# A change to a kernel

A Trainium2 kernel in Tile for eight cores. Each change is traced through the code before it is run; then its result is given, and at the end why.

## The inputs

From the reference program:

~~~python
kernel_name = 'mk_prb_d2_jaxref_r8_932597'
~~~

The reference program's inputs, by name, type and shape, before any split over the cores:

~~~text
L0_attn_x: bfloat16 [2, 1024, 512]
L0_attn_Wq: bfloat16 [512, 512]
L0_attn_bq: bfloat16 [512]
L0_attn_Wk: bfloat16 [512, 16]
L0_attn_bk: bfloat16 [16]
L0_attn_Wv: bfloat16 [512, 16]
L0_attn_bv: bfloat16 [16]
L0_attn_Wo: bfloat16 [512, 512]
L0_attn_bo: bfloat16 [512]
L0_ffn_w_gate_up: bfloat16 [2752, 512]
L0_ffn_w_down: bfloat16 [512, 1376]
L1_attn_Wq: bfloat16 [512, 512]
L1_attn_Wk: bfloat16 [512, 128]
L1_attn_Wv: bfloat16 [512, 128]
L1_attn_Wo: bfloat16 [512, 512]
L1_ffn_W_base: bfloat16 [512, 512]
L1_ffn_b_base: bfloat16 [512]
L1_ffn_W_router: bfloat16 [8, 512]
L1_ffn_lora_A: bfloat16 [8, 16, 512]
L1_ffn_lora_B: bfloat16 [8, 512, 16]
~~~

## The kernel

This version passes the check below.

~~~python
import numpy as np
from concourse import bass, mybir
BF = mybir.dt.bfloat16
F32 = mybir.dt.float32
U32 = mybir.dt.uint32
ACT = mybir.ActivationFunctionType
OP = mybir.AluOpType
EPS = 1e-5
WGU = 4 * 344
WMI = 4 * 81
WDN = 12 * 64
WLB = 64
WTOT = WGU + WMI + WDN + WLB
OM = WGU
OD = WGU + WMI
OL = WGU + WMI + WDN
KV0 = 256 + 34
KV1 = 128 + 136
def input_shard_spec():
    s = ("core_a", "core_b", "hbm")
    return {
        "L0_ffn_w_gate_up": (s, None),
        "L0_ffn_w_down": (s, None),
        "L1_ffn_W_base": (s, None),
        "L1_ffn_W_router": (s, None),
        "L1_ffn_lora_A": (s, None, None),
        "L1_ffn_lora_B": (None, s, None),
    }
def _rope_tables():
    inv = 1.0 / 10000.0 ** (np.arange(0, 16, 2, dtype=np.float32) / np.float32(16))
    ang = np.arange(1024, dtype=np.float32)[:, None] * inv[None, :].astype(np.float32)
    cos, sin = np.cos(ang).astype(np.float32), np.sin(ang).astype(np.float32)
    r = np.arange(128)
    pair = (r % 16) // 2
    c = cos[:, pair].T
    s = sin[:, pair].T * np.where(r % 2 == 0, -1.0, 1.0)[:, None]
    both = np.stack([c, s]).astype(np.float32)
    return np.ascontiguousarray(both.reshape(2, 128, 8, 128).transpose(2, 1, 0, 3))
def _perm():
    p = np.zeros((128, 128), np.float32)
    r = np.arange(128)
    p[r, r ^ 1] = 1.0
    return p
def _core_table():
    t = np.zeros((8, 128, 8), np.float32)
    r = np.arange(128)
    for pid in range(8):
        j = pid % 4
        for k in range(1, 4):
            t[pid, :, k - 1] = 1.0 if (j + k) % 4 > j else 0.0
            t[pid, :, k + 2] = 1.0 - t[pid, 0, k - 1]
        t[pid, :, 6] = (r // 16) % 2 == 0
        t[pid, :, 7] = (r // 16) % 2 == 1
    return t
def kernel(tc, ins, outs):
    nc = tc.nc
    out = outs[0]
    groups = [list(range(8))]
    x = ins["L0_attn_x"][:].rearrange("b n d -> (b n) d")
    from contextlib import ExitStack
    with ExitStack() as es:
        pool = es.enter_context(tc.sbuf_pool(name="main", bufs=1))
        work = es.enter_context(tc.sbuf_pool(name="work", bufs=2))
        ppool = es.enter_context(tc.sbuf_pool(name="probs", bufs=5))
        psS3 = es.enter_context(tc.psum_pool(name="psS3", bufs=1))
        psS2 = es.enter_context(tc.psum_pool(name="psS2", bufs=1))
        psA = es.enter_context(tc.psum_pool(name="psA", bufs=1))
        psM = es.enter_context(tc.psum_pool(name="psM", bufs=2))
        def T(name, shape, dt=BF):
            return pool.tile(list(shape), dt, name=name)
        rope_d = nc.inline_tensor(_rope_tables(), name="rope_tab")
        core_d = nc.inline_tensor(_core_table(), name="core_tab")
        perm_d = nc.inline_tensor(_perm(), name="perm_tab")
        every_kv0 = T("every_kv0", [128, 8, KV0])
        every_w = T("every_w", [128, 8, WTOT])
        every_kv1 = T("every_kv1", [128, 2, 8, KV1])
        every_yB = T("every_yB", [128, 8, 512])
        every_yA = T("every_yA", [128, 2, 8, 256])
        cc = es.enter_context(
            tc.collective(
                replica_groups=groups,
                shared_outs=[every_kv0[:], every_w[:], every_kv1[:], every_yB[:], every_yA[:]],
                sems=7,
            )
        )
        sems = cc.sems
        def bcast(k, dst, src):
            cc.remote_dma_broadcast_einops(dst, src, remote_sem=sems[k], repeat="R p f -> S p R f")
            cc.wait_inc(sems[k], 16, acquire=[dst])
        ps = nc.sync.partition_id()
        offB = nc.sync.snap((ps + (ps & 4)) * 128)
        offA = nc.sync.snap(((ps & 4) * 2 + (7 - (ps & 3))) * 128)
        cB = nc.sync.snap(ps & 3)
        cA = nc.sync.snap(7 - (ps & 3))
        offs = [offB, offA]
        xs = [T("xB", [128, 512]), T("xA", [128, 512])]
        for c in range(2):
            nc.sync.dma_start(out=xs[c][:], in_=x[bass.ds(offs[c], 128), :])
        def ld(name, shape, src, eng=None, dt=BF):
            t = T(name, shape, dt)
            (eng or nc.sync).dma_start(out=t[:], in_=src)
            return t
        def row(name, src, n, eng=None):
            return ld(name, [128, n], src[:].unsqueeze(0).to_broadcast([128, n]), eng)
        wk = ld("wk", [128, 4, 16], ins["L0_attn_Wk"][:].rearrange("(k p) n -> p k n", p=128), nc.scalar)
        bk = row("bk", ins["L0_attn_bk"], 16, nc.scalar)
        wq = ld("wq", [128, 4, 512], ins["L0_attn_Wq"][:].rearrange("(k p) n -> p k n", p=128), nc.scalar)
        wv = ld("wv", [128, 4, 16], ins["L0_attn_Wv"][:].rearrange("(k p) n -> p k n", p=128), nc.scalar)
        bv = row("bv", ins["L0_attn_bv"], 16, nc.scalar)
        bq = row("bq", ins["L0_attn_bq"], 512, nc.scalar)
        ctab = T("ctab", [128, 8], F32)
        nc.sync.dma_start(out=ctab[:], in_=core_d[bass.ds(ps, 1), :, :].rearrange("o p f -> p (o f)"))
        st_gu = T("st_gu", [128, 3, 512])
        gu = ins["L0_ffn_w_gate_up"]
        nc.sync.dma_start(out=st_gu[:, 0:2, :], in_=gu[0:256, :].rearrange("(t p) n -> p t n", p=128))
        nc.sync.dma_start(out=st_gu[0:88, 2, :], in_=gu[256:344, :])
        st_m = T("st_m", [81, 512])
        nc.sync.dma_start(out=st_m[0:64, :], in_=ins["L1_ffn_W_base"][:])
        nc.sync.dma_start(out=st_m[64:80, :], in_=ins["L1_ffn_lora_A"][:].rearrange("e r d -> (e r) d"))
        nc.sync.dma_start(out=st_m[80:81, :], in_=ins["L1_ffn_W_router"][:])
        st_dn = ld("st_dn", [64, 1376], ins["L0_ffn_w_down"][:])
        st_lb = ld("st_lb", [64, 8, 16], ins["L1_ffn_lora_B"][:].rearrange("e o r -> o e r"))
        bo = row("bo", ins["L0_attn_bo"], 512)
        wo0 = T("wo0", [128, 4, 512])
        wo0v = ins["L0_attn_Wo"][:].rearrange("(kb m a d) n -> a kb m d n", kb=2, m=8, a=2)
        for a in range(2):
            for kb in range(2):
                nc.sync.dma_start(out=wo0[:, 2 * a + kb, :], in_=wo0v[a, kb])
        wk1 = ld("wk1", [128, 4, 128], ins["L1_attn_Wk"][:].rearrange("(k p) n -> p k n", p=128))
        wv1 = ld("wv1", [128, 4, 128], ins["L1_attn_Wv"][:].rearrange("(k p) n -> p k n", p=128))
        rope = [T("ropeB", [128, 2, 128], F32), T("ropeA", [128, 2, 128], F32)]
        for c, r in ((0, cB), (1, cA)):
            nc.sync.dma_start(out=rope[c][:], in_=rope_d[bass.ds(r, 1), :, :, :].rearrange("o p t n -> p (o t) n"))
        permf = ld("permf", [128, 128], perm_d[:], dt=F32)
        wq1r = ld("wq1r", [128, 4, 512], ins["L1_attn_Wq"][:].rearrange("(k p) n -> p k n", p=128))
        wo1 = T("wo1", [128, 4, 512])
        wo1v = ins["L1_attn_Wo"][:].rearrange("(i ph q) n -> i q ph n", i=4, ph=4)
        for i in range(4):
            nc.sync.dma_start(out=wo1[32 * i : 32 * i + 32, :, :], in_=wo1v[i])
        bb = row("bb", ins["L1_ffn_b_base"], 512)
        ident = T("ident", [128, 128])
        nc.gpsimd.memset(ident[:], 0.0)
        nc.gpsimd.affine_select(
            out=ident[:], in_=ident[:], pattern=[[-1, 128]], compare_op=OP.not_equal, fill=1.0, base=0, channel_multiplier=1
        )
        tri = T("tri", [128, 128])
        nc.gpsimd.memset(tri[:], 1.0)
        nc.gpsimd.affine_select(
            out=tri[:], in_=tri[:], pattern=[[1, 128]], compare_op=OP.is_ge, fill=0.0, base=0, channel_multiplier=-1
        )
        inv = T("inv", [128, 128])
        nc.vector.memset(inv[:], 1.0 / 128.0)
        mhalf = T("mhalf", [128, 1], F32)
        nc.vector.memset(mhalf[:], -0.5)
        iota8 = T("iota8", [128, 8], F32)
        for e in range(8):
            nc.gpsimd.memset(iota8[:, e : e + 1], float(e))
        kvs0 = T("kvs0", [128, KV0])
        nc.vector.memset(kvs0[:, 256:290], 1.0)
        wkr = T("wkr", [128, 4, 128])
        bkr = T("bkr", [128, 128])
        kv1s = [T("kv1sB", [128, KV1]), T("kv1sA", [128, KV1])]
        for c in range(2):
            nc.gpsimd.memset(kv1s[c][:, 128:264], 1.0)
        wsend = T("wsend", [128, WTOT])
        nc.gpsimd.memset(wsend[:, OD : OD + WDN], 0.0)
        def misc(shape, dt=F32):
            return psM.tile(shape, dt, name="misc")
        def layernorm(src, dst):
            st = work.tile([128, 6], F32, name="bnst")
            nc.vector.bn_stats(st[:], src)
            mv = work.tile([128, 2], F32, name="bnmv")
            nc.vector.bn_aggr(mv[:], st[:])
            ve = work.tile([128, 1], F32, name="bnve")
            nc.vector.tensor_scalar(out=ve[:], in0=mv[:, 1:2], scalar1=EPS, scalar2=None, op0=OP.add)
            rs = work.tile([128, 1], F32, name="bnrs")
            nc.gpsimd.tensor_tensor(out=rs[:], in0=ve[:], in1=mhalf[:], op=OP.pow)
            nc.vector.tensor_scalar(out=dst, in0=src, scalar1=mv[:, 0:1], scalar2=rs[:, 0:1], op0=OP.subtract, op1=OP.mult)
        xnT = T("xnT", [128, 4, 2, 128])
        def ln_T(src, dstT, c):
            xn = work.tile([128, 512], BF, name="xn")
            layernorm(src, xn[:])
            tp = misc([128, 4, 128], BF)
            for k in range(4):
                nc.tensor.transpose(tp[:, k, :], xn[:, 128 * k : 128 * k + 128], ident[:])
            nc.vector.tensor_copy(dstT[:, :, c, :], tp[:])
        Q0 = [T("Q0B", [128, 2, 4, 128]), T("Q0A", [128, 2, 4, 128])]
        kvp = psS2.tile([128, 2, 512], F32, name="s2")
        def k0(c):
            for k in range(4):
                nc.tensor.matmul(kvp[:, c, 0:128], lhsT=wkr[:, k], rhs=xnT[:, k, c], start=(k == 0), stop=False)
            nc.tensor.matmul(kvp[:, c, 0:128], lhsT=bkr[:], rhs=inv[:], start=False, stop=True)
            nc.vector.tensor_copy(kvs0[:, 128 * c : 128 * c + 128], kvp[:, c, 0:128])
        def v0(c):
            for k in range(4):
                nc.tensor.matmul(kvp[:, c, 128:144], lhsT=xnT[:, k, c], rhs=wv[:, k], start=(k == 0), stop=False)
            nc.tensor.matmul(kvp[:, c, 128:144], lhsT=inv[:], rhs=bv[:], start=False, stop=True)
            nc.vector.tensor_copy(kvs0[:, 256 + 17 * c : 272 + 17 * c], kvp[:, c, 128:144])
        def q0_mm(c, qp, ct):
            for k in range(4):
                nc.tensor.matmul(qp[:, ct, :], lhsT=wq[:, k, 128 * ct : 128 * ct + 128], rhs=xnT[:, k, c], start=(k == 0), stop=False)
            nc.tensor.matmul(qp[:, ct, :], lhsT=bq[:, 128 * ct : 128 * ct + 128], rhs=inv[:], start=False, stop=True)
        def q0_ev(c, qp):
            for a in range(2):
                nc.vector.tensor_scalar(
                    out=Q0[c][:, a], in0=qp[:], scalar1=ctab[:, 6 + a : 7 + a], scalar2=None, op0=OP.mult
                )
        nc.vector.tensor_copy(wkr[:].rearrange("p k (r d) -> p k r d", d=16), wk[:].unsqueeze(2).to_broadcast([128, 4, 8, 16]))
        nc.vector.tensor_copy(bkr[:].rearrange("p (r d) -> p r d", d=16), bk[:].unsqueeze(1).to_broadcast([128, 8, 16]))
        ln_T(xs[0][:], xnT, 0)
        k0(0)
        qpB = misc([128, 4, 128])
        for ct in range(4):
            q0_mm(0, qpB, ct)
        ln_T(xs[1][:], xnT, 1)
        q0_ev(0, qpB)
        k0(1)
        for c in range(2):
            v0(c)
        bcast(0, every_kv0[:], kvs0[:])
        def wt_gu(kk):
            box = {}
            def part(kl):
                if kl == 0:
                    box["tp"] = misc([128, 2, 344], BF)
                tp = box["tp"]
                k = 2 * kk + kl
                for t, sz in ((0, 128), (1, 128), (2, 88)):
                    nc.tensor.transpose(
                        tp[:, kl, 128 * t : 128 * t + sz], st_gu[0:sz, t, 128 * k : 128 * k + 128], ident[0:sz, 0:sz]
                    )
                if kl == 1:
                    nc.vector.tensor_copy(wsend[:, 688 * kk : 688 * kk + 688], tp[:].rearrange("p a b -> p (a b)"))
            return [lambda: part(0), lambda: part(1)]
        def wt_m():
            tp = misc([128, 4, 82], BF)
            for k in range(4):
                nc.tensor.transpose(tp[:, k, 0:81], st_m[:, 128 * k : 128 * k + 128], ident[0:81, 0:81])
            nc.vector.tensor_copy(wsend[:, OM : OM + WMI].rearrange("p (k c) -> p k c", k=4), tp[:, :, 0:81])
        def wt_dn():
            box = {}
            def part(h):
                if h == 0:
                    box["tp"] = misc([128, 4, 3, 64], BF)
                tp = box["tp"]
                for r in (2 * h, 2 * h + 1):
                    for t, sz in ((0, 128), (1, 128), (2, 88)):
                        i0 = 344 * r + 128 * t
                        nc.tensor.transpose(tp[0:sz, r, t, :], st_dn[:, i0 : i0 + sz], ident[0:64, 0:64])
                if h == 1:
                    dst = wsend[:, OD : OD + WDN].rearrange("p (r t c) -> p r t c", r=4, t=3)
                    nc.vector.tensor_scalar(out=dst[:, :, 0:2, :], in0=tp[:, :, 0:2, :], scalar1=0.5, scalar2=None, op0=OP.mult)
                    nc.vector.tensor_scalar(out=dst[0:88, :, 2, :], in0=tp[0:88, :, 2, :], scalar1=0.5, scalar2=None, op0=OP.mult)
            return [lambda: part(0), lambda: part(1)]
        def wt_lb():
            tp = misc([128, 64], BF)
            nc.tensor.transpose(tp[:], st_lb[:].rearrange("p e r -> p (e r)"), ident[0:64, 0:64])
            nc.vector.tensor_copy(wsend[:, OL : OL + WLB], tp[:])
        def wt_send():
            bcast(1, every_w[:], wsend[:])
        def gu_w(R, t, sz, k):
            return every_w[:, R, 344 * k + 128 * t : 344 * k + 128 * t + sz]
        def mi_w(k, c0, c1):
            return every_w[:, :, OM + 81 * k + c0 : OM + 81 * k + c1]
        hT = T("hT", [128, 12, 2, 128])
        def ffn_tile(idx):
            R, t = idx // 3, idx % 3
            sz = 88 if t == 2 else 128
            box = {}
            def mm(u):
                fp = box["fp"]
                for k in range(4):
                    nc.tensor.matmul(
                        fp[0:sz, u, :], lhsT=gu_w(R + 4 * u, t, sz, k), rhs=xnT[:, k].rearrange("p c n -> p (c n)"),
                        start=(k == 0), stop=(k == 3),
                    )
            def p0():
                box["fp"] = misc([128, 2, 256])
                mm(0)
                box["th"] = work.tile([128, 256], F32, name="th")
                nc.scalar.activation(box["th"][0:sz], box["fp"][0:sz, 0, :], ACT.Tanh, scale=0.5)
            def p1():
                mm(1)
                fp, th = box["fp"], box["th"]
                t1 = work.tile([128, 256], F32, name="t1")
                nc.vector.scalar_tensor_tensor(out=t1[0:sz], in0=th[0:sz], scalar=1.0, in1=fp[0:sz, 0, :], op0=OP.add, op1=OP.mult)
                nc.vector.tensor_tensor(
                    out=hT[0:sz, idx].rearrange("p c n -> p (c n)"), in0=t1[0:sz], in1=fp[0:sz, 1, :], op=OP.mult
                )
            return [p0, p1]
        okt = T("okt", [128, 12, 16], F32)
        nc.gpsimd.memset(okt[:], 1.0)
        nphase = [0]
        class Stream:
            def __init__(self):
                self.q = []
                self.cols = 0
                self.slot = 0
                self.lag = []
                self.fill = []
                self.ncap = 0
            def cap(self):
                return 1536 if self.ncap % 2 == 0 else 1024
            def add(self, u):
                self.q.append(u)
                self.cols += u["cols"]
                if self.cols >= self.cap():
                    self.emit()
            def emit(self):
                if not self.q:
                    return
                us, n, cap = self.q, self.cols, self.cap()
                self.q, self.cols = [], 0
                if cap == 1536:
                    s = psS3.tile([128, 1536], F32, name="s3")
                else:
                    s = psS2.tile([128, 1024], F32, name="s2")
                self.ncap += 1
                o = 0
                for u in us:
                    i = u["i"]
                    nc.tensor.matmul(
                        s[:, o : o + u["cols"]], lhsT=u["k"]()[32 * i : 32 * i + 32, :], rhs=u["q"]()[32 * i : 32 * i + 32],
                        start=True, stop=True, tile_position=(32 * i, 0),
                    )
                    u["o"] = o
                    o += u["cols"]
                p = ppool.tile([128, 1536], BF, name="p")
                nc.scalar.activation(p[:, 0:n], s[:, 0:n], ACT.Exp, scale=0.25)
                o = 0
                while o < len(us):
                    if us[o].get("mask"):
                        e = o
                        while e < len(us) and us[e].get("mask"):
                            e += 1
                        a0, a1 = us[o]["o"], us[e - 1]["o"] + us[e - 1]["cols"]
                        v = p[:, a0:a1].rearrange("p (c n) -> p c n", n=128)
                        nc.vector.tensor_tensor(
                            out=v, in0=v, in1=tri[:].unsqueeze(1).to_broadcast([128, (a1 - a0) // 128, 128]), op=OP.mult
                        )
                        o = e
                    else:
                        o += 1
                self.lag.append((us, p))
                if len(self.lag) > 1:
                    self.flush()
                self.run_fill()
                self.slot += 1
            def run_fill(self):
                while self.fill and self.fill[0][0] <= self.slot:
                    self.fill.pop(0)[1]()
            def flush(self):
                us, p = self.lag.pop(0)
                for u in us:
                    for acc, sec, v in u["av"]:
                        t = acc.get()
                        acc["left"] -= 1
                        for n in range(u["cols"] // 128):
                            nc.tensor.matmul(
                                t[:, sec + u["h"] + n, :], lhsT=p[:, u["o"] + 128 * n : u["o"] + 128 * n + 128], rhs=v(u["i"], u["a"]),
                                start=(acc["first"] and n == 0), stop=(acc["left"] == 0 and n == u["cols"] // 128 - 1),
                                skip_group_check=True,
                            )
                        acc["first"] = False
                    for acc, sec, v in u["av"]:
                        for (lft, fn) in list(acc["ends"]):
                            if acc["left"] <= lft:
                                acc["ends"].remove((lft, fn))
                                fn(acc.get())
            def drain(self):
                self.emit()
                while self.lag:
                    self.flush()
                while self.fill:
                    self.fill.pop(0)[1]()
        class Acc(dict):
            def __init__(self, left):
                super().__init__(left=left, first=True, ends=[], t=None)
            def get(self):
                if self["t"] is None:
                    self["t"] = psA.tile([128, 16, 17], F32, name="acc")
                return self["t"]
        st = Stream()
        def normalize(acc, dst, ni, ncol):
            nh = ni * ncol
            r = work.tile([128, 16], F32, name="rden")
            nc.vector.reciprocal(r[:, 0:nh], acc[:, :, 16])
            nc.vector.tensor_tensor(
                out=dst, in0=acc[:, :, 0:16].rearrange("p (i c) d -> p i c d", c=ncol),
                in1=r[:, 0:nh].rearrange("p (i c) -> p i c", c=ncol).unsqueeze(3).to_broadcast([128, ni, ncol, 16]), op=OP.mult,
            )
            nc.vector.tensor_tensor(out=okt[:, nphase[0], 0:nh], in0=acc[:, :, 16], in1=r[:, 0:nh], op=OP.max)
            nphase[0] += 1
        kvl0 = T("kvl0", [128, 3, KV0])
        pv = nc.vector.partition_id()
        partner = [None] + [nc.vector.snap((pv & 4) + ((pv + t) & 3)) for t in range(1, 4)]
        def recv_kv0(t):
            nc.vector.tensor_copy(kvl0[:, t - 1, :], every_kv0[:, bass.ds(partner[t], 1), :].rearrange("p o f -> p (o f)"))
        o0 = [T("o0B", [128, 512]), T("o0A", [128, 512])]
        def phase0(c, a, on_end):
            acc = Acc(32)
            def end(t):
                normalize(t, o0[c][:, 256 * a : 256 * a + 256].rearrange("p (c i d) -> p i c d", c=4, i=4), 4, 4)
                on_end(c, a)
            acc["ends"].append((0, end))
            for t in range(4):
                src = kvs0[:] if t == 0 else kvl0[:, t - 1]
                for cc_ in range(2):
                    for i in range(4):
                        st.add({
                            "i": i, "a": a, "cols": 512, "h": 4 * i,
                            "k": lambda src=src, cc_=cc_: src[:, 128 * cc_ : 128 * cc_ + 128],
                            "q": lambda: Q0[c][:, a].rearrange("p c n -> p (c n)"),
                            "av": [(acc, 0, lambda i, a, src=src, cc_=cc_: src[:, 256 + 17 * cc_ : 273 + 17 * cc_])],
                        })
        xn1T = T("xn1T", [128, 4, 2, 128])
        x1 = [T("x1B", [128, 512], F32), T("x1A", [128, 512], F32)]
        Q1 = T("Q1", [128, 2, 2, 4, 128])
        wq1 = T("wq1", [128, 4, 4, 128])
        perm = T("perm", [128, 128])
        zt = [None, None]
        def prep_w1():
            nc.gpsimd.tensor_copy(perm[:], permf[:])
            vq = wq1r[:].rearrange("p k (g c d) -> p k c g d", g=8, c=4)
            for k in range(4):
                for ct in range(4):
                    nc.gpsimd.tensor_copy(wq1[:, k, ct].rearrange("p (g d) -> p g d", g=8), vq[:, k, ct])
        def z_begin(c):
            zt[c] = misc([128, 512])
            nc.tensor.matmul(zt[c][:], lhsT=ident[:], rhs=xs[c][:], start=True, stop=False)
            nc.tensor.matmul(zt[c][:], lhsT=inv[:], rhs=bo[:], start=False, stop=False)
        def z_down(c, r):
            for k in range(3 * r, 3 * r + 3):
                sz = 88 if k % 3 == 2 else 128
                nc.tensor.matmul(
                    zt[c][:], lhsT=hT[0:sz, k, c], rhs=every_w[0:sz, :, OD + 64 * k : OD + 64 * k + 64], start=False, stop=False
                )
        def z_wo(c, a):
            tp = misc([128, 2, 128], BF)
            for k in range(2):
                nc.tensor.transpose(tp[:, k, :], o0[c][:, 256 * a + 128 * k : 256 * a + 128 * k + 128], ident[:])
            oT = work.tile([128, 2, 128], BF, name="oT")
            nc.vector.tensor_copy(oT[:], tp[:])
            for k in range(2):
                nc.tensor.matmul(zt[c][:], lhsT=oT[:, k], rhs=wo0[:, 2 * a + k], start=False, stop=(a == 1 and k == 1))
        def post0_x(c, act):
            ln_T(zt[c][:], xn1T, c)
            if act:
                nc.scalar.activation(x1[c][:], zt[c][:], ACT.Copy)
            else:
                nc.vector.tensor_copy(x1[c][:], zt[c][:])
        def evict(dst, src, act):
            if act:
                nc.scalar.activation(dst, src, ACT.Copy)
            else:
                nc.vector.tensor_copy(dst, src)
        def rope_apply(dst, pa, c, n, act):
            cos = rope[c][:, 0:1, :].to_broadcast([128, n, 128])
            sin = rope[c][:, 1:2, :].to_broadcast([128, n, 128])
            raw = work.tile([128, n, 128], BF, name="rraw")
            evict(raw[:], pa, act)
            t1 = work.tile([128, n, 128], BF, name="rt1")
            nc.vector.tensor_tensor(out=t1[:], in0=pa, in1=cos, op=OP.mult)
            sw = misc([128, n, 128])
            nc.tensor.matmul(sw[:], lhsT=perm[:], rhs=raw[:], start=True, stop=True)
            t2 = work.tile([128, n, 128], BF, name="rt2")
            nc.vector.tensor_tensor(out=t2[:], in0=sw[:], in1=sin, op=OP.mult)
            nc.vector.tensor_tensor(out=dst, in0=t1[:], in1=t2[:], op=OP.add)
        def post0_kv(c, act=False):
            kp = misc([128, 2, 128])
            for k in range(4):
                nc.tensor.matmul(kp[:, 0, :], lhsT=wk1[:, k], rhs=xn1T[:, k, c], start=(k == 0), stop=(k == 3))
            for k in range(4):
                nc.tensor.matmul(kp[:, 1, :], lhsT=xn1T[:, k, c], rhs=wv1[:, k], start=(k == 0), stop=(k == 3))
            nc.vector.tensor_copy(
                kv1s[c][:, 128:264].rearrange("p (g d) -> p g d", d=17)[:, :, 0:16], kp[:, 1].rearrange("p (g d) -> p g d", d=16)
            )
            rope_apply(kv1s[c][:, 0:128].unsqueeze(1), kp[:, 0:1, :], c, 1, act)
            bcast(2 + c, every_kv1[:, c], kv1s[c][:])
        def post0_q(c, h, act=False):
            qp = misc([128, 2, 128])
            for cl in range(2):
                for k in range(4):
                    nc.tensor.matmul(qp[:, cl, :], lhsT=wq1[:, k, 2 * h + cl], rhs=xn1T[:, k, c], start=(k == 0), stop=(k == 3))
            q = work.tile([128, 2, 128], BF, name="q1")
            rope_apply(q[:], qp[:], c, 2, act)
            for a in range(2):
                nc.vector.tensor_scalar(
                    out=Q1[:, c, a, 2 * h : 2 * h + 2], in0=q[:], scalar1=ctab[:, 6 + a : 7 + a], scalar2=None, op0=OP.mult
                )
        z1 = [T("z1B", [128, 512], F32), T("z1A", [128, 512], F32)]
        loraA = T("loraA", [128, 4, 8, 16])
        def prep_lora():
            for k in range(4):
                nc.gpsimd.tensor_copy(loraA[:, k], mi_w(k, 64, 80))
        def ffn1(c):
            lp = misc([128, 8])
            for k in range(4):
                nc.tensor.matmul(lp[:], lhsT=xn1T[:, k, c], rhs=mi_w(k, 80, 81).rearrange("p r o -> p (r o)"), start=(k == 0), stop=(k == 3))
            lg = work.tile([128, 8], F32, name="lg")
            nc.vector.tensor_copy(lg[:], lp[:])
            m8 = work.tile([128, 8], F32, name="m8")
            i8 = work.tile([128, 8], U32, name="i8")
            nc.vector.max_with_indices(m8[:], i8[:], lg[:])
            fi = work.tile([128, 2], F32, name="fi")
            nc.vector.tensor_copy(fi[:], i8[:, 0:2])
            dl = work.tile([128, 1], F32, name="dl")
            nc.vector.tensor_tensor(out=dl[:], in0=m8[:, 1:2], in1=m8[:, 0:1], op=OP.subtract)
            ee = work.tile([128, 1], F32, name="ee")
            nc.scalar.activation(ee[:], dl[:], ACT.Exp)
            den = work.tile([128, 1], F32, name="den")
            nc.vector.tensor_scalar(out=den[:], in0=ee[:], scalar1=1.0, scalar2=0.5, op0=OP.add, op1=OP.mult)
            w0 = work.tile([128, 1], F32, name="w0")
            nc.vector.reciprocal(w0[:], den[:])
            w1 = work.tile([128, 1], F32, name="w1")
            nc.vector.tensor_tensor(out=w1[:], in0=w0[:], in1=ee[:], op=OP.mult)
            s0 = work.tile([128, 8], F32, name="s0")
            nc.vector.tensor_scalar(out=s0[:], in0=iota8[:], scalar1=fi[:, 0:1], scalar2=w0[:, 0:1], op0=OP.is_equal, op1=OP.mult)
            s1 = work.tile([128, 8], F32, name="s1")
            nc.vector.tensor_scalar(out=s1[:], in0=iota8[:], scalar1=fi[:, 1:2], scalar2=w1[:, 0:1], op0=OP.is_equal, op1=OP.mult)
            we = work.tile([128, 8], BF, name="we")
            nc.vector.tensor_tensor(out=we[:], in0=s0[:], in1=s1[:], op=OP.add)
            wr = work.tile([128, 8, 16], BF, name="wr")
            nc.vector.tensor_copy(wr[:], we[:].unsqueeze(2).to_broadcast([128, 8, 16]))
            hp = misc([128, 2, 128])
            nc.tensor.matmul(hp[:, 0, :], lhsT=wr[:].rearrange("p e r -> p (e r)"), rhs=ident[:], start=True, stop=True)
            wT = work.tile([128, 128], F32, name="wT")
            nc.vector.tensor_copy(wT[:], hp[:, 0, :])
            for k in range(4):
                nc.tensor.matmul(hp[:, 1, :], lhsT=loraA[:, k].rearrange("p e r -> p (e r)"), rhs=xn1T[:, k, c], start=(k == 0), stop=(k == 3))
            hs = work.tile([128, 128], BF, name="hs")
            nc.vector.tensor_tensor(out=hs[:], in0=hp[:, 1, :], in1=wT[:], op=OP.mult)
            z = misc([128, 512])
            for k in range(4):
                nc.tensor.matmul(z[:], lhsT=xn1T[:, k, c], rhs=mi_w(k, 0, 64), start=(k == 0), stop=False)
            nc.tensor.matmul(z[:], lhsT=inv[:], rhs=bb[:], start=False, stop=False)
            nc.tensor.matmul(z[:], lhsT=hs[:], rhs=every_w[:, :, OL : OL + 64], start=False, stop=True)
            nc.vector.tensor_tensor(out=z1[c][:], in0=z[:], in1=x1[c][:], op=OP.add)
        isel = [None] + [nc.vector.snap(partner[t] + (8 - (((pv & 3) + t) & 4) * 2)) for t in range(1, 4)]
        qsel = [None] + [nc.vector.snap(1 - ((((pv & 3) + t) & 4) >> 2)) for t in range(1, 4)]
        KVP = T("KVP", [128, 3, KV1])
        KS = T("KS", [128, 3, 128])
        VS = T("VS", [128, 3, 2, 136])
        QS = T("QS", [128, 3, 2, 4, 128])
        ev1 = every_kv1[:].rearrange("p c r f -> p (c r) f")
        def recv_cross(t):
            src = every_kv1[:, 0][:, bass.ds(partner[t], 1), :].rearrange("p o f -> p (o f)")
            nc.vector.tensor_copy(KVP[:, t - 1], src)
        def recv_sel(t):
            src = ev1[:, bass.ds(isel[t], 1), :].rearrange("p o f -> p (o f)")
            nc.vector.tensor_copy(KS[:, t - 1], src[:, 0:128])
            for a in range(2):
                m = ctab[:, t - 1 : t] if a else ctab[:, t + 2 : t + 3]
                nc.vector.tensor_scalar(out=VS[:, t - 1, a], in0=src[:, 128:264], scalar1=m, scalar2=None, op0=OP.mult)
        def recv_q(t):
            nc.vector.tensor_copy(
                QS[:, t - 1].rearrange("p a c n -> p (a c n)"),
                Q1[:, bass.ds(qsel[t], 1)].rearrange("p o a c n -> p (o a c n)"),
            )
        def vg(t):
            return lambda i, a: t[:, 17 * (2 * i + a) : 17 * (2 * i + a) + 17]
        o1 = [T("o1B", [128, 4, 128]), T("o1A", [128, 4, 128])]
        pB = T("pB", [128, 2, 16, 17], F32)
        def diagB(a):
            acc = Acc(4)
            acc["ends"].append((0, lambda t: nc.vector.tensor_copy(pB[:, a], t[:])))
            for i in range(4):
                st.add({
                    "i": i, "a": a, "cols": 512, "h": 4 * i, "mask": True,
                    "k": lambda: kv1s[0][:, 0:128], "q": lambda: Q1[:, 0, a].rearrange("p c n -> p (c n)"),
                    "av": [(acc, 0, vg(kv1s[0][:, 128:264]))],
                })
        def job(kind, t=0):
            if kind == "diagA":
                return kv1s[1][:, 0:128], Q1[:, 1], [(8, vg(kv1s[1][:, 128:264]))], True
            if kind == "own":
                return kv1s[0][:, 0:128], Q1[:, 1], [(8, vg(kv1s[0][:, 128:264]))], False
            if kind == "cross":
                return KVP[:, t - 1, 0:128], Q1[:, 1], [(8, vg(KVP[:, t - 1, 128:264]))], False
            return KS[:, t - 1], QS[:, t - 1], [(0, vg(VS[:, t - 1, 0])), (8, vg(VS[:, t - 1, 1]))], False
        def phase1(ph, order, on_end):
            a, ch = ph // 2, ph % 2
            jobs = [job(*o) for o in order]
            total = sum(4 * len(j[2]) for j in jobs)
            acc = Acc(total)
            seq = [sec for pr in range(0, len(jobs), 2) for _ in range(4) for j in jobs[pr : pr + 2] for sec, _ in j[2]]
            lastB = max(n for n, v in enumerate(seq) if v == 0) + 1
            lastA = max(n for n, v in enumerate(seq) if v == 8) + 1
            def endB(t):
                u = work.tile([128, 8, 17], F32, name="accB")
                nc.vector.tensor_tensor(
                    out=u[:].rearrange("p (i c) d -> p i c d", c=2), in0=t[:, 0:8].rearrange("p (i c) d -> p i c d", c=2),
                    in1=pB[:, a].rearrange("p (i c) d -> p i c d", c=4)[:, :, 2 * ch : 2 * ch + 2, :], op=OP.add,
                )
                normalize(u[:], o1[0][:, ph].rearrange("p (i c d) -> p i c d", i=4, c=2), 4, 2)
                on_end(0, ph)
            def endA(t):
                normalize(t[:, 8:16], o1[1][:, ph].rearrange("p (i c d) -> p i c d", i=4, c=2), 4, 2)
                on_end(1, ph)
            acc["ends"] += [(total - lastB, endB), (total - lastA, endA)]
            for pr in range(0, len(jobs), 2):
                for i in range(4):
                    for ks, q, avs, diag in jobs[pr : pr + 2]:
                        st.add({
                            "i": i, "a": a, "cols": 256, "h": 2 * i, "mask": diag,
                            "k": lambda ks=ks: ks, "q": lambda q=q: q[:, a, 2 * ch : 2 * ch + 2].rearrange("p c n -> p (c n)"),
                            "av": [(acc, sec, v) for sec, v in avs],
                        })
        o1T = [T("o1TB", [128, 4, 128]), T("o1TA", [128, 4, 128])]
        ov = out[:].rearrange("b (k p) n -> b k p n", p=128)
        def o1_T(c, ph):
            tp = misc([128, 128], BF)
            nc.tensor.transpose(tp[:], o1[c][:, ph], ident[:])
            nc.vector.tensor_copy(o1T[c][:, ph], tp[:])
        def wo1_mm(z, c, ph, n0, n1):
            nc.tensor.matmul(z[:, n0:n1], lhsT=o1T[c][:, ph], rhs=wo1[:, ph, n0:n1], start=(ph == 0), stop=(ph == 3), skip_group_check=True)
        zl = [None, None]
        def z1_pre(c):
            zl[c] = misc([128, 512])
            for h in range(1 if c == 0 else 2):
                n0, n1 = (0, 512) if c == 0 else (256 * h, 256 * h + 256)
                for ph in range(3):
                    nc.tensor.matmul(
                        zl[c][:, n0:n1], lhsT=o1T[c][:, ph], rhs=wo1[:, ph, n0:n1],
                        start=(ph == 0 and h == 0), stop=False, skip_group_check=True,
                    )
        def post1(c):
            z = zl[c]
            if c == 0:
                nc.tensor.matmul(z[:], lhsT=o1T[c][:, 3], rhs=wo1[:, 3], start=False, stop=True, skip_group_check=True)
                y = work.tile([128, 512], BF, name="yB")
                nc.vector.tensor_tensor(out=y[:], in0=z[:], in1=z1[c][:], op=OP.add)
                bcast(4, every_yB[:], y[:])
                for b in range(2):
                    nc.sync.dma_start(out=ov[b, 0:4].rearrange("k p n -> p k n"), in_=every_yB[:, 4 * b : 4 * b + 4])
                return
            for h in range(2):
                n0, n1 = 256 * h, 256 * h + 256
                nc.tensor.matmul(z[:, n0:n1], lhsT=o1T[c][:, 3], rhs=wo1[:, 3, n0:n1], start=False, stop=(h == 1), skip_group_check=True)
                y = work.tile([128, 256], BF, name="yA")
                nc.vector.tensor_tensor(out=y[:], in0=z[:, n0:n1], in1=z1[c][:, n0:n1], op=OP.add)
                bcast(5 + h, every_yA[:, h], y[:])
                for r in range(8):
                    eng = nc.sync if r % 2 == 0 else nc.scalar
                    eng.dma_start(out=ov[r // 4, 7 - r % 4][:, n0:n1], in_=every_yA[:, h, r])
        def at(n, f):
            st.fill.append((n, f))
        for t in range(1, 4):
            at(1, lambda t=t: recv_kv0(t))
        n = 1
        for f in wt_gu(0) + wt_gu(1) + [wt_m] + wt_dn() + [wt_lb]:
            at(n, f)
            n += 1
        at(n, wt_send)
        qbox = {}
        def q0A(h):
            if h == 0:
                qbox["q"] = misc([128, 4, 128])
            q0_mm(1, qbox["q"], 2 * h)
            q0_mm(1, qbox["q"], 2 * h + 1)
            if h == 1:
                q0_ev(1, qbox["q"])
        at(10, lambda: q0A(0))
        at(11, lambda: q0A(1))
        at(11, prep_w1)
        n = 13
        for idx in range(12):
            for f in ffn_tile(idx):
                at(n, f)
                n += 1
        at(n, lambda: z_begin(0))
        for r in range(4):
            at(n + r, lambda r=r: z_down(0, r))
        n += 4
        at(n, lambda: z_wo(0, 0))
        at(n + 1, lambda: z_wo(0, 1))
        at(n + 1, lambda: post0_x(0, False))
        at(n + 2, lambda: post0_kv(0))
        at(n + 3, lambda: post0_q(0, 0))
        at(n + 4, lambda: post0_q(0, 1))
        at(n + 4, prep_lora)
        n += 5
        at(n, lambda: z_begin(1))
        for r in range(4):
            at(n + r, lambda r=r: z_down(1, r))
        at(n + 4, lambda: z_wo(1, 0))
        def on_end0(c, a):
            if (c, a) == (1, 1):
                z_wo(1, 1)
                post0_x(1, True)
                post0_q(1, 0, True)
                post0_q(1, 1, True)
                post0_kv(1, True)
                for t in range(1, 4):
                    recv_cross(t)
                for t in range(1, 4):
                    recv_q(t)
                for t in range(1, 4):
                    recv_sel(t)
        for c in range(2):
            for a in range(2):
                phase0(c, a, on_end0)
        diagB(0)
        diagB(1)
        st.emit()
        while st.lag:
            st.flush()
        def on_end1(c, ph):
            o1_T(c, ph)
            if ph == 3:
                post1(c)
        base = st.slot
        at(base + 3, lambda: ffn1(0))
        at(base + 7, lambda: ffn1(1))
        at(base + 20, lambda: z1_pre(0))
        at(base + 24, lambda: z1_pre(1))
        A1 = [("own",)] + [("cross", t) for t in (1, 2, 3)]
        V1 = [("var", t) for t in (1, 2, 3)]
        for ph in range(3):
            phase1(ph, A1 + [("diagA",)] + V1, on_end1)
        phase1(3, V1 + A1 + [("diagA",)], on_end1)
        st.drain()
~~~

## The check

Each version is built for the chip and then run in the instruction-level simulator with its race detector on. The run must end, and the outputs must be finite and agree with the reference within bounds. A version can fail by a data race, a semaphore race, a deadlock, NaN or inf, wrong values, a read of memory that it has not written, or a refusal by the build. The simulator fills memory that was never written with NaN and refuses most reads of bytes that still belong to an earlier tile. Tile gives a tile its slot at its first write; tiles of one tag take their slots in the order in which the code first writes them, while other ready work may be reordered; a deadlock over slots is found when the kernel is built.

## Change 1, to the kernel above

~~~diff
--- before.py
+++ after.py
@@ -150,6 +150,11 @@
         )
         inv = T("inv", [128, 128])
         nc.vector.memset(inv[:], 1.0 / 128.0)
+        warm = T("warm", [128, 512])
+        nc.vector.memset(warm[:], 0.5)
+        wps = psS3.tile([128, 1536], F32, name="s3")
+        for n in range(16):
+            nc.tensor.matmul(wps[:, 512 * (n % 3) : 512 * (n % 3) + 512], lhsT=inv[:], rhs=warm[:], start=True, stop=True)
         mhalf = T("mhalf", [128, 1], F32)
         nc.vector.memset(mhalf[:], -0.5)
         iota8 = T("iota8", [128, 8], F32)
@@ -299,6 +304,7 @@
                 self.lag = []
                 self.fill = []
                 self.ncap = 0
+                self.warm = {}
             def cap(self):
                 return 1536 if self.ncap % 2 == 0 else 1024
             def add(self, u):
@@ -316,6 +322,8 @@
                 else:
                     s = psS2.tile([128, 1024], F32, name="s2")
                 self.ncap += 1
+                for _ in range(self.warm.get(self.slot, 0)):
+                    nc.tensor.matmul(s[:, 0:512], lhsT=inv[:], rhs=warm[:], start=True, stop=True)
                 o = 0
                 for u in us:
                     i = u["i"]
@@ -342,7 +350,7 @@
                     else:
                         o += 1
                 self.lag.append((us, p))
-                if len(self.lag) > 1:
+                if len(self.lag) > 2:
                     self.flush()
                 self.run_fill()
                 self.slot += 1
@@ -419,7 +427,9 @@
         wq1 = T("wq1", [128, 4, 4, 128])
         perm = T("perm", [128, 128])
         zt = [None, None]
+        xbo = T("xbo", [128, 512], F32)
         def prep_w1():
+            nc.gpsimd.tensor_tensor(out=xbo[:], in0=xs[0][:], in1=bo[:], op=OP.add)
             nc.gpsimd.tensor_copy(perm[:], permf[:])
             vq = wq1r[:].rearrange("p k (g c d) -> p k c g d", g=8, c=4)
             for k in range(4):
@@ -427,13 +437,14 @@
                     nc.gpsimd.tensor_copy(wq1[:, k, ct].rearrange("p (g d) -> p g d", g=8), vq[:, k, ct])
         def z_begin(c):
             zt[c] = misc([128, 512])
-            nc.tensor.matmul(zt[c][:], lhsT=ident[:], rhs=xs[c][:], start=True, stop=False)
-            nc.tensor.matmul(zt[c][:], lhsT=inv[:], rhs=bo[:], start=False, stop=False)
+            if c == 1:
+                nc.tensor.matmul(zt[c][:], lhsT=ident[:], rhs=xs[c][:], start=True, stop=False)
+                nc.tensor.matmul(zt[c][:], lhsT=inv[:], rhs=bo[:], start=False, stop=False)
         def z_down(c, r):
             for k in range(3 * r, 3 * r + 3):
                 sz = 88 if k % 3 == 2 else 128
                 nc.tensor.matmul(
-                    zt[c][:], lhsT=hT[0:sz, k, c], rhs=every_w[0:sz, :, OD + 64 * k : OD + 64 * k + 64], start=False, stop=False
+                    zt[c][:], lhsT=hT[0:sz, k, c], rhs=every_w[0:sz, :, OD + 64 * k : OD + 64 * k + 64], start=(c == 0 and k == 0), stop=False
                 )
         def z_wo(c, a):
             tp = misc([128, 2, 128], BF)
@@ -444,11 +455,12 @@
             for k in range(2):
                 nc.tensor.matmul(zt[c][:], lhsT=oT[:, k], rhs=wo0[:, 2 * a + k], start=False, stop=(a == 1 and k == 1))
         def post0_x(c, act):
-            ln_T(zt[c][:], xn1T, c)
             if act:
+                ln_T(zt[c][:], xn1T, c)
                 nc.scalar.activation(x1[c][:], zt[c][:], ACT.Copy)
             else:
-                nc.vector.tensor_copy(x1[c][:], zt[c][:])
+                nc.vector.tensor_tensor(out=x1[c][:], in0=zt[c][:], in1=xbo[:], op=OP.add)
+                ln_T(x1[c][:], xn1T, c)
         def evict(dst, src, act):
             if act:
                 nc.scalar.activation(dst, src, ACT.Copy)
@@ -697,6 +709,10 @@
                     recv_q(t)
                 for t in range(1, 4):
                     recv_sel(t)
+        for n in range(13):
+            st.warm[n] = 1
+        for n in range(54, 90):
+            st.warm[n] = 1
         for c in range(2):
             for a in range(2):
                 phase0(c, a, on_end0)
~~~

### Trace

1. Hunks in order.
   - Setup: new SBUF tile `warm` [128,512] bf16. New PSUM tile `wps`, tag `s3`, 3 banks, takes 16 matmuls.
   - `Stream.__init__`: dict `self.warm`.
   - `emit`: optional warm matmul into `s[:, 0:512]` before the score matmuls.
   - `emit`: flush condition goes from `len(self.lag) > 1` to `> 2`.
   - `prep_w1`: new tile `xbo` F32 [128,512], written on GpSimd from `xs[0]` and `bo`.
   - `z_begin`: the two seed matmuls run only for c=1.
   - `z_down`: `start=(c == 0 and k == 0)`.
   - `post0_x`: the c=0 branch adds `xbo` into `x1[0]` and normalizes that.
   - Main: `st.warm` set to 1 for slots 0..12 and 54..89.

2. `wps` matmuls. Operands are `inv` (memset just before) and `warm` (memset just before), both bf16 in SBUF. The output slices 0:512, 512:1024 and 1024:1536 are 2 KiB each, one bank per matmul. Does an unread `s3` tile block the first score tile? Its release depends only on its own 16 writes, which wait on two memsets, so no cycle forms. PSUM stays at 3+2+1+2 = 8 banks, because the tag `s3` already exists.

3. Warm matmul in `emit`. Can it spoil scores? It writes columns 0:512 of `s`. The score units then cover those columns with `start=True`. In phase 0 the first unit is 512 wide. In phase 1 the first two 256-wide units cover the bank; the second's start clears bits, not data, and nothing accumulates onto the first. Slot 54 holds one 512-column unit, still covering the bank. The Trainium skill's PSUM page has `first_mm` overwrite its outputs, and its TensorE page has matmuls complete in program order, so the 0.5 values do not survive. No fault here.

4. `xbo`. GpSimd reads bf16 SBUF and writes F32 SBUF, with no PSUM operand. It is written in a fill at slot 11 and first read in `post0_x(0, False)`. That fill's slot: `ffn_tile` parts occupy 13..36, `z_begin(0)` is 37, `z_down(0, r)` are 37..40, `z_wo(0,0)` is 41, `z_wo(0,1)` and `post0_x` are 42. 11 comes before 42, so the bytes are there.

5. `zt[0]` without a seed. The first write is `z_down(0,0)`, k=0, sz=88 only when k%3==2, so k=0 contracts 128 rows and writes all 128x512 outputs with start. Later k add onto it; `z_wo` a=1,k=1 stops. The missing x + bo arrives through `xbo`: `x1 = zt + xbo`, one PSUM input and one SBUF input on VectorE. `ln_T` then reads F32 SBUF. Value is the same sum. For c=1 the old path is intact, since `start` is False and the seed remains.

6. Lag, phase 0. Slot s now flushes slot s-2 instead of s-1. Units are 512 wide: even slots take 3, odd take 2. Phase (0,1) ends with unit 64; slots 0..23 hold 60, slot 24 holds 61-63, slot 25 holds 64-65. It is flushed at slot 27, and `z_wo(0,1)` runs at 42. Phase (1,0) ends with unit 96: slots 0..37 hold 95, slot 38 holds 96, flushed at 40; `z_wo(1,0)` runs at 50. Phase (1,1) ends with unit 128: 26*3+25*2 = 128, so slot 50, flushed at 52. By then `z_begin(1)` (46), `z_down(1, r)` (46..49) and `z_wo(1,0)` (50) have been issued. At most three `p` tiles are pending against `bufs=5`. Phase 0 tolerates the lag.

7. Lag, diagonals. The 8 units fill slot 51 (2), slot 52 (3), slot 53 (2), and `st.emit()` sends the last at slot 54. The loop `while st.lag: st.flush()` empties the lag. So `base = st.slot` is 55, and `ncap` is 55, odd, so the first phase-1 cap is 1024.

8. Lag, phase 1. Units are 256 wide: base+even takes 4, base+odd takes 6. Each phase has 8 jobs times 4 values of i = 32 units. Do the fills pinned at `base + 20` and `base + 24` still find their inputs? `z1_pre(0)` at base+20 reads `o1T[c][:, ph]` for `for ph in range(3)`, so it needs `o1T[0][:, 2]`. That column is written by `o1_T(0, 2)`, called from `on_end1` through `endB` of phase 2.
   - Phase 2 is units 65..96. Its last pair is (var 2, var 3), so section 0's last entry lies in the final unit and `endB` needs unit 96 flushed.
   - Slots base+0..base+18: ten of 4 and nine of 6 = 94 units. Slot base+19 brings the count to 100, so unit 96 sits in base+19.

9. Order at base+20. In `emit` the flush precedes `self.run_fill()`. With `> 1`, emit base+20 flushed base+19, so `o1_T(0, 2)` came just before `z1_pre(0)`. With `> 2`, emits base+0 and base+1 flush nothing, base+2 flushes base+0, and emit base+20 flushes base+18, ending at unit 94. Phase 2 has two units left, so `endB` has not fired. Then `self.fill[0][0] <= self.slot` holds with 20 <= 20 and `z1_pre(0)` is traced.
   Its ph=2 matmul takes `lhsT=o1T[0][:, 2]`. The only writer of those bytes is the copy in `o1_T(0, 2)`, traced one slot later, at base+21. Could dependency tracking rescue the order? It follows the traced order: the later copy becomes a write after this read, so the read truly comes first. The tile `o1T[0]` was first written by ph=0, but column block 2 has never been written, and `pool` has one buffer with no earlier writer of that name. The matmul therefore reads unwritten bytes.

10. Remaining fills. `z1_pre(1)` at base+24 needs `o1T[1][:, 0:3]`, complete at base+21. `ffn1(0)` and `ffn1(1)` at base+3 and base+7 read data from phase 0 fills and `on_end0`. `post1(0)` needs unit 112, in base+22 (114 units), flushed at base+24, after `z1_pre(0)`. No other fill is broken.

11. SBUF growth is 1024 + 2048 bytes; the named tiles, `work` and `probs` come to roughly 197 KiB against about 208, more than 5 KiB clear.

12. Weighing. The warm matmuls, `xbo` and the restructured residual hold. The extra lag moves phase 2's end to base+21 while `z1_pre(0)` stays at base+20. The order is fixed in the trace, so this happens on every schedule: a read of the never-written third block of `o1T[0]`. Its NaN fill would otherwise pass through `zl[0]` into the chunk B output. The forecast is a failure by a read of unwritten memory, with NaN as its consequence.

Verdict before the run: it reads memory that it has not written, or goes out of bounds (chance of passing: 3 in 100).

### Result

The version read memory that it had not written, or went out of bounds.

~~~text
concourse.bass_interp.WorkerFailure: Worker process crashed during simulation: 1 (exit code 1), 2 (exit code 1), 3 (exit code 1), 4 (exit code 1), 5 (exit code 1), 6 (exit code 1), 7 (exit code 1), 8 (exit code 1)
Worker 1 raised RuntimeError: Attempt to read data for sbuf tensor o1TB_342 (id: 81) accessed memory that's uninitialized
(The other workers' errors are in this exception's `raised`, and on stderr.)
~~~

## Trying a fix

Step 9 already found this fault: the message's sbuf tensor o1TB_342 (id: 81) is `o1T[0]`, named "o1TB", read unwritten by `z1_pre(0)`. The repair must trace that fill after `o1_T(0, 2)`, at base+21 at the earliest; the deeper lag can then stay.

~~~diff
--- before.py
+++ after.py
@@ -729,5 +729,5 @@
         at(base + 3, lambda: ffn1(0))
         at(base + 7, lambda: ffn1(1))
-        at(base + 20, lambda: z1_pre(0))
+        at(base + 21, lambda: z1_pre(0))
         at(base + 24, lambda: z1_pre(1))
         A1 = [("own",)] + [("cross", t) for t in (1, 2, 3)]
~~~

Emit base+21 flushes base+19, which holds unit 96, before `run_fill`, so all three blocks of `o1T[0]` are written first. Chunk B's last section 0 entry is unit 111, in base+22 and flushed at base+24, so `post1(0)` still follows `z1_pre(0)`. `zl[1]` begins after that flush, so the two `misc` slots suffice. The main risk is a value or slot fault elsewhere that the first read hid. Chance of passing: 92 in 100.

The patched version passed the check.

The patched version passed, which confirms that base+21 is late enough for `z1_pre(0)`. It was not run on a chip. The patch cures the fault: the fill now follows the flush of unit 96, and the deeper lag stays, as do the warm matmuls and `xbo`. The start of `zl[0]` moves one slot later. The fill remains pinned to a number, so it could also be called from `on_end1` after `o1_T(0, 2)`.

## Why change 1 failed

A read traced before the only write of its bytes gets unwritten memory; this rule comes from the code and the message. Before the change, `len(self.lag) > 1` let the emit of base+20 flush base+19 just before `self.run_fill()`, and that order alone protected the fill.

A chip would be harmed too: the code places the matmul before the copy, so stale SBUF contents would enter chunk B (not run).

The trace in hindsight. Steps 8 and 9 decided it: 94 units through base+18, unit 96 in base+19, and the flush one slot too late for the fill at base+20.

Step 10 has one false number, "needs unit 112". In phase 3 the second pair is var 3 and own, so the last section-0 unit is the fifteenth of the phase, unit 111. It also lies in base+22 (111 to 114), so the flush at base+24 stands.

The SBUF estimate of step 11 recounts to 201812 bytes unpadded, about 197 KiB. The result settles that the build took the added tiles and that `o1T[0]` was read too early. The patched version, which keeps the warm matmuls and `xbo`, passed with them. No step rested on left-out lines.

To carry over. When a software pipeline's lag is lengthened, recount for every work item pinned to a slot number whether its producer's flush still comes before it, above all where the old margin was the order of flush and fill inside one slot.
